# A change to a kernel

A Trainium2 kernel in raw Bass. Each change is traced through the code before it is run; then its result is given, and at the end why.

## The kernel

This version passes the check below. Parts that the changes do not touch are left out, as marked.

~~~python
from contextlib import ExitStack
import concourse.bass as bass
from concourse import mybir
class Item:
    def __init__(self, at, per, c, total):
        self.at, self.per, self.c, self.total = at, per, c, total
        self.index = c if at is None else at * per + c
    def of(self, ring, passes=0):
        slot = self.c % ring
        n = self.c // ring + passes * len(range(slot, self.total, ring))
        if self.at is not None:
            n = self.at * (self.per // ring) + n if self.per != ring else self.at + n
        return slot, n
    def last(self):
        return self.at is None and self.c == self.total - 1
def run_steps(eng, per_turn, stages):
    def events(turn):
        found = []
        for order, (lag, stage, items, total, lo, hi) in enumerate(stages):
            for j in range(items):
                i = turn * items + j - lag
                if lo <= i < hi:
                    found.append((j / items, order, i, i < 4 or i == total - 1))
        return sorted(found)
    def run(turn, at):
        for _, order, i, _ in events(turn):
            lag, stage, items, total, lo, hi = stages[order]
            if at is None:
                stage(Item(None, items, i, total))
            else:
                stage(Item(at, items, i - turn * items, total))
    first = min((s[0] + s[4]) // s[2] for s in stages)
    end = max(-(-(s[0] + s[5]) // s[2]) for s in stages)
    kinds = [([(p, o) for p, o, _, _ in events(t)], any(e[3] for e in events(t))) for t in range(first, end)]
    t = first
    while t < end:
        stretch = 1
        while t + stretch < end and not kinds[t - first][1] and kinds[t + stretch - first] == kinds[t - first]:
            stretch += 1
        if stretch >= 3 and t > 0:
            with eng.Fori(t, t + stretch) as at:
                run_at_loop(stages, events(t), t, at)
        else:
            for s in range(t, t + stretch):
                run(s, None)
        t += stretch
def run_at_loop(stages, found, turn, at):
    for _, order, i, _ in found:
        lag, stage, items, total, lo, hi = stages[order]
        stage(Item(at, items, i - turn * items, total))
def gnn_kernel(nc, x, src, dst, edge_attr, w0, b0, g0, be0, w1, b1, g1, be1, mw1, mb1, mw2, mb2, out):
# ... lines 52 to 56 left out
    N, D = x.shape
    E = src.shape[0]
    P, S = 128, 8
    BLOCK = P * S
    BLOCKS = -(-N // BLOCK)
    PADDED = BLOCKS * BLOCK
    TAIL_P = (N - (BLOCKS - 1) * BLOCK) // S
    U = 4
    GROUP = P * U
    GROUPS = -(-E // GROUP)
    PER_P = GROUPS * U
    TAIL_E = (E - (GROUPS - 1) * GROUP) // U
    WIDE = D + 1
    SPARE = PADDED
    COLS = BLOCKS * S
    HALF = COLS // 2
    EPS = 1e-5
    HS = S // 2 * D
    HB = BLOCK // 2
# ... lines 76 to 83 stand in the diff
                        for n, w in (("accum_d", D), ("accum_w", WIDE)))
    tables, accums, widths = (table_d, table_w, table_d), (accum_d, accum_w, accum_d), (D, WIDE, D)
    skip = nc.dram_tensor("skip", (PADDED, D), fp32, kind="Internal").ap()
    def rows(t, blk, parts=P):
        return t[ds(blk * BLOCK, parts * S), :].rearrange("(p s) d -> p (s d)", s=S)
    def wide(t, w):
        return t[:, 0:S * w].rearrange("p (s d) -> p s d", s=S)
    def row(v):
        return v.rearrange("(a d) -> a d", a=1)
    def block_parts(it):
        return TAIL_P if it.last() else P
    def edge_parts(it):
# ... lines 96 to 105 stand in the diff
    def four_back(it):
        return it.at is not None or it.c >= 4
    ctx = ExitStack()
    with ctx:
        def sb(name, shape, dt=fp32):
            return ctx.enter_context(nc.sbuf_tensor(name, shape, dt))
        def sbs(name, n, shape, dt=fp32):
            return [sb(f"{name}{i}_", shape, dt) for i in range(n)]
        def sem(name):
            return ctx.enter_context(nc.semaphore(name))
        def sems(name, n):
            return [sem(f"{name}{i}") for i in range(n)]
# ... lines 118 to 139 left out
        earliest = sb("earliest", [P, GROUPS, U])
# ... lines 141 to 154 left out
        before = sb("before", [P, U, GROUP], bf16)
# ... lines 156 to 163 left out
        got = sbs("got", 4, [P, U, WIDE])
        attr = sbs("attr", 2, [P, U, D])
        message = sbs("message", 2, [P, U, D])
        summed = sbs("summed", 2, [P, U, WIDE])
        x_in = sbs("x_in", 4, [P, S, D])
        a_in = sbs("a_in", 2, [P, S * WIDE])
        scaled = sbs("scaled", 2, [P, S * WIDE])
        turned = sbs("turned", 2, [D + 2, BLOCK])
        hidden = sbs("hidden", 2, [D + 1, BLOCK])
        tanhs = sbs("tanhs", 4, [P, S, D])
        normed = sbs("normed", 2, [P, S, D])
# ... lines 175 to 180 stand in the diff
        mean2, mdiff, m2sum, mdiff2, var, rstd, ln_a, ln_b = (
            sbs(n, 4, [P, S]) for n in ("mean2", "mdiff", "m2sum", "mdiff2", "var", "rstd", "ln_a", "ln_b"))
        stats_b = sbs("stats_b", 4, [P, S, 6])
        mean2_b, mdiff_b, m2sum_b, mdiff2_b, var_b, rstd_b, ln_b_b = (
            sbs(n + "_b", 4, [P, S]) for n in ("mean2", "mdiff", "m2sum", "mdiff2", "var", "rstd", "ln_b"))
# ... lines 186 to 190 left out
        edges_in = sem("edges_in")
        weights_in = sem("weights_in")
        spare_zeroed = sem("spare_zeroed")
        consts_ready = sem("consts_ready")
        fill = sem("fill")
        ones_ready = sem("ones_ready")
        index_ready = sem("index_ready")
        index_step = sem("index_step")
        tail_clear = sem("tail_clear")
        last_ready = sem("last_ready")
        left_in = sem("left_in")
        least_ready = sem("least_ready")
        least_turned = sem("least_turned")
        ahead_ready = sem("ahead_ready")
        w1_ready = sem("w1_ready")
        be0_w1 = sem("be0_w1")
        root_step = sem("root_step")
        hot_ready = sems("hot_ready", 2)
        hot_part_ready = sems("hot_part_ready", 2)
        part_taken = sems("part_taken", 2)
        hot_used = sems("hot_used", 2)
        deg_ready = sem("deg_ready")
        deg_root = sem("deg_root")
        newton_step = sem("newton_step")
        dis_ready = sem("dis_ready")
        begun = sem("begun")
        sp_begun = sem("sp_begun")
        c_in, c_scaled, c_turned, c_evicted, c_mm = (
            sems(n, 2) for n in ("c_in", "c_scaled", "c_turned", "c_evicted", "c_mm"))
        c_tanh, c_step, c_var, c_rstd, c_ab, c_applied, c_column, c_stored = (
            sems(n, 4) for n in ("c_tanh", "c_step", "c_var", "c_rstd", "c_ab", "c_applied", "c_column", "c_stored"))
        d_shifted, d_gained, d_summed, d_skip, d_skip_stored = (
            sems(n, 2) for n in ("d_shifted", "d_gained", "d_summed", "d_skip", "d_skip_stored"))
        d_x, d_step, d_var, d_rstd, d_ab, d_relu = (
            sems(n, 4) for n in ("d_x", "d_step", "d_var", "d_rstd", "d_ab", "d_relu"))
        m_stored = sems("m_stored", 4)
        m_turned, m_evicted, m_mm1, m_hidden, m_mm2, m_out = (
            sems(n, 2) for n in ("m_turned", "m_evicted", "m_mm1", "m_hidden", "m_mm2", "m_out"))
        e_row, e_same, e_rows, e_step, e_mm, e_summed, e_added, e_attr, e_sum, e_msg = (
            sems(n, 2) for n in ("e_row", "e_same", "e_rows", "e_step", "e_mm", "e_summed", "e_added", "e_attr",
                                 "e_sum", "e_msg"))
        e_src, e_got = sems("e_src", 4), sems("e_got", 4)
        def all_done(eng, ring_sems, total, passes, value):
            for j, s in enumerate(ring_sems):
                eng.wait_ge(s, value * passes * len(range(j, total, len(ring_sems))))
# ... lines 236 to 246 left out
        def _(sp):
            sp.wait_ge(tail_clear, 1)
# ... lines 249 to 254 left out
            sp.wait_ge(last_ready, 1)
            sp.dma_start(left_dst[1:P, :], last_dst[0:P - 1, :]).then_inc(left_in, 16)
            for tile, w, b in ((w0a, w0, b0), (mw2a, mw2, mb2)):
                sp.dma_start(tile[0:D, :], w).then_inc(weights_in, 16)
                sp.dma_start(tile[D:D + 1, :], row(b)).then_inc(weights_in, 16)
            sp.dma_start(w1s[:, :], w1).then_inc(weights_in, 16)
            sp.dma_start(w1a[D + 1:D + 2, :], row(b1)).then_inc(weights_in, 16)
            sp.dma_start(mw1s[:, :], mw1).then_inc(weights_in, 16)
            for tile, v in ((mb1s, mb1), (g0c, g0), (be0c, be0)):
                sp.dma_start(tile[:, :], v.rearrange("(d a) -> d a", a=1)).then_inc(weights_in, 16)
            for tile, v in ((gain1, g1), (shift1, be1)):
                sp.dma_start(tile[:, :], row(v).to_broadcast([P, D])).then_inc(weights_in, 16)
            sp.wait_ge(consts_ready, 1)
            for t, w in ((accum_d, D), (accum_w, WIDE)):
                sp.dma_start(t[SPARE:SPARE + GROUP, :].rearrange("(p u) d -> p (u d)", u=U),
# ... lines 270 to 282 stand in the diff
                    if r == 0 and lead != LEAD:
                        sp.wait_ge(e_rows[j], n)
                    edges = edge_parts(it) * U
                    sp.dma_start(dst_row[j][:, 0:edges],
                                 row(dst)[:, ds(it.index * GROUP, edges)].to_broadcast([P, edges])
                                 ).then_inc(e_row[j], 16)
                def load_attr(it):
                    j, n = it.of(2)
                    sp.wait_ge(e_sum[j], n)
                    parts = edge_parts(it)
                    sp.dma_start(attr[j][0:parts, :, :].rearrange("p u d -> p (u d)"),
# ... lines 294 to 300 stand in the diff
                def load_accum(it):
                    j, n = it.of(2, r)
                    if r < 2:
                        sp.wait_ge(c_scaled[j], n)
                    else:
                        last = Item(it.at, 2 * it.per, 2 * it.c - 3, 2 * BLOCKS)
                        if it.at is not None or it.c >= 2:
                            q, m = last.of(2)
                            sp.wait_ge(m_turned[q], m + 1)
                    sp.dma_start(a_in[j][:, 0:S * widths[r]], rows(accums[r], it.index)
                                 ).then_inc(c_in[j], 16)
                def load_early(it):
                    group_added(it)
                    load_accum(it)
                def load_late(it):
                    all_done(sp, e_added, GROUPS, r + 1, 16 * U)
                    load_accum(it)
                def load_x(it):
                    j, n = it.of(4)
                    if r == 1:
                        q, m = Item(it.at, it.per, it.c - 4, BLOCKS).of(2)
                        if it.at is not None or it.c >= 4:
                            sp.wait_ge(d_shifted[q], m + 1)
                        parts = block_parts(it)
                        sp.dma_start(x_in[j][0:parts, :, :].rearrange("p s d -> p (s d)"),
                                     rows(x, it.index, parts)).then_inc(d_x[j], 16)
                    else:
                        if it.at is not None or it.c >= 4:
                            q, m = Item(it.at, 2 * it.per, 2 * it.c - 7, 2 * BLOCKS).of(2)
                            sp.wait_ge(m_out[q], m + 1)
                        sp.dma_start(x_in[j][:, :, :].rearrange("p s d -> p (s d)"),
                                     rows(skip, it.index)).then_inc(d_x[j], 16)
                if r == 2:
                    all_done(sp, d_skip_stored, BLOCKS, 1, 16)
# ... lines 335 to 345 stand in the diff
            def stage(it):
                j, n = it.of(2)
                q, m = it.of(4, 1)
                eng.wait_ge(d_x[q], 16 * (m + 1))
                eng.wait_ge(d_summed[j], n)
                eng.tensor_tensor(shifted[j][:, :, :], x_in[q][:, :, :],
                                  shift1[:, :].unsqueeze(1).to_broadcast([P, S, D]), ALU.add
                                  ).then_inc(d_shifted[j], 1)
            return stage
        def add_skip(eng):
            def stage(it):
                j, n = it.of(2)
                q, m = it.of(4)
                eng.wait_ge(d_relu[q], m + 1)
                eng.wait_ge(d_skip_stored[j], 16 * n)
                eng.tensor_tensor(x_plus_h[j][:, :, :], x1[q][:, :, :], wide(h_out[q], D), ALU.add
                                  ).then_inc(d_skip[j], 1)
            return stage
        @block.gpsimd
        def _(pool):
            pool.memset(zeros[:, :], 0.0)
            pool.memset(neg_half[:, :], -0.5)
            pool.memset(ident[:, :], 0.0).then_inc(fill, 1)
# ... lines 369 to 376 stand in the diff
            def hot_parts(it):
                j, n = it.of(2)
                pool.wait_ge(hot_used[j], n)
                pool.wait_ge(part_taken[j], n + 1)
                pool.sem_inc(begun, 1)
                for u in range(U // 2, U):
                    last = pool.tensor_scalar(hot_part[j][:, u, :], count_up[:, 0:P], part_slot[j][:, u:u + 1], None,
                                              ALU.is_equal)
                last.then_inc(hot_part_ready[j], 1)
            pool.wait_ge(consts_ready, 1)
            run_steps(pool, 4, [groups(0, hot_parts)])
            def power(var_ready, var_t, rstd_t, rstd_ready, passes=0):
                def stage(it):
                    j, n = it.of(4, passes)
                    pool.wait_ge(var_ready[j], n + 1)
# ... lines 392 to 402 stand in the diff
                    j, n = it.of(2, r)
                    pool.wait_ge(e_summed[j], n + 1)
                    pool.wait_ge(e_rows[j], n + 1)
                    pool.wait_ge(e_added[1 - j], 16 * U * (n + j))
                    pool.sem_inc(begun, 1)
                    parts = edge_parts(it)
                    for u in range(U):
                        pool.indirect_dma_start(
                            out=accums[r][:, :],
                            out_offset=bass.IndirectOffsetOnAxis(ap=row_slot[j][0:parts, u:u + 1], axis=0),
                            in_=summed[j][0:parts, u, 0:widths[r]], in_offset=None, compute_op=ALU.add
                        ).then_inc(e_added[j], 16)
                def gather(it):
# ... lines 416 to 418 left out
                    parts = edge_parts(it)
                    for u in range(U):
                        pool.indirect_dma_start(
                            out=got[j][0:parts, u, 0:widths[r]], out_offset=None, in_=tables[r][:, :],
# ... lines 423 to 434 stand in the diff
        def _(dve):
            dve.memset(dst_i[:, PER_P - U:PER_P], PADDED)
            dve.memset(src_i[:, PER_P - U:PER_P], 0).then_inc(tail_clear, 1)
# ... lines 438 to 468 left out
            dve.scalar_tensor_tensor(out=first_sp[:, :], in0=rise[:, :, :].rearrange("p g u -> p (g u)"), scalar=0.0,
                                     in1=dst_sp[:, :], op0=ALU.not_equal, op1=ALU.mult).then_inc(index_ready, 1)
# ... lines 471 to 480 left out
            def one_hot(it):
                j, n = it.of(2)
                dve.wait_ge(hot_used[j], n)
                for u in range(U):
                    last = dve.tensor_scalar(hot_col[j][:, u, :], count_up[:, :], col_f[:, ds(it.index * U + u, 1)],
                                             None, ALU.is_equal)
                for u in range(U // 2):
                    last = dve.tensor_scalar(hot_part[j][:, u, :], count_up[:, 0:P],
                                             part_f[:, ds(it.index * U + u, 1)], None, ALU.is_equal)
                last.then_inc(hot_ready[j], 1)
            run_steps(dve, 4, [groups(0, one_hot)])
            dve.wait_ge(weights_in, 16 * 12)
            dve.tensor_scalar(w1a[0:D, :], w1s[:, :], g0c[:, :], None, ALU.mult).then_inc(w1_ready, 1)
            dve.wait_ge(be0_w1, 1)
            dve.tensor_copy(w1a[D:D + 1, :], ps_out[1][0:1, 0, 0:D]).then_inc(w1_ready, 1)
            dve.tensor_scalar(deg[:, :].rearrange("p (h c) -> p h c", h=2), ps_turn[:, :, 0:HALF], 1.0, None,
# ... lines 497 to 500 left out
            dve.tensor_tensor(newton[:, :], dis[:, :], dis[:, :], ALU.mult).then_inc(newton_step, 1)
            dve.wait_ge(newton_step, 2)
            dve.scalar_tensor_tensor(out=deg[:, :], in0=newton[:, :], scalar=-0.5, in1=deg[:, :],
                                     op0=ALU.mult, op1=ALU.mult).then_inc(newton_step, 1)
            dve.wait_ge(newton_step, 3)
            dve.scalar_tensor_tensor(out=dis[:, :], in0=deg[:, :], scalar=1.5, in1=dis[:, :],
                                     op0=ALU.add, op1=ALU.mult).then_inc(dis_ready, 1)
            def variance(st, m2, md, ms, md2, va, step, src_t, var_ready, passes=0):
# ... lines 509 to 516 stand in the diff
                    dve.tensor_tensor(m2[j][:, :], st[j][:, :, 1], st[j][:, :, 4], ALU.add)
                    dve.scalar_tensor_tensor(out=ms[j][:, :], in0=st[j][:, :, 2], scalar=EPS * D,
                                             in1=st[j][:, :, 5], op0=ALU.add, op1=ALU.add)
                    dve.wait_ge(s, 3 * n + 2)
                    dve.scalar_tensor_tensor(out=md2[j][:, :], in0=md[j][:, :], scalar=0.25, in1=md[j][:, :],
                                             op0=ALU.mult, op1=ALU.mult).then_inc(s, 1)
                    dve.wait_ge(s, 3 * n + 3)
# ... lines 524 to 530 stand in the diff
                var0(it)
            def scales0(it):
                j, n = it.of(4)
                dve.wait_ge(c_rstd[j], n + 1)
                dve.wait_ge(c_applied[j], n)
                dve.tensor_tensor(ln_a[j][:, :], rstd[j][:, :], dis[:, ds(it.index * S, S)], ALU.mult
                                  ).then_inc(c_ab[j], 1)
                dve.wait_ge(c_ab[j], 2 * n + 1)
                dve.scalar_tensor_tensor(out=ln_b[j][:, :], in0=mean2[j][:, :], scalar=-0.5, in1=ln_a[j][:, :],
                                         op0=ALU.mult, op1=ALU.mult).then_inc(c_ab[j], 1)
            def apply0(it):
# ... lines 542 to 555 stand in the diff
                    dve.wait_ge(e_mm[j], n)
                    parts = edge_parts(it)
                    for u in range(U):
                        last = dve.tensor_scalar(same[j][0:parts, u, 0:parts * U], dst_row[j][0:parts, 0:parts * U],
                                                 dst_f[0:parts, ds(it.index * U + u, 1)], None, ALU.is_equal)
                    last.then_inc(e_same[j], 1)
                def choose(it):
                    j, n = it.of(2)
                    parts = edge_parts(it)
                    for u in range(U):
                        last = dve.scalar_tensor_tensor(
# ... lines 567 to 569 left out
                    last.then_inc(e_step[j], 1)
# ... lines 571 to 584 left out
                def add_attr(it):
# ... lines 586 to 589 left out
                    dve.wait_ge(e_mm[j], n + 2 * len(range(j, GROUPS, 2)))
                    parts = edge_parts(it)
# ... lines 592 to 596 left out
                stages = [groups(-2, compare)]
# ... lines 598 to 602 left out
                def scale(it):
# ... lines 604 to 610 left out
                def stats1(it):
# ... lines 612 to 614 left out
                def root(it):
                    j, n = it.of(4, r + 1)
                    done = it.index * ROOT_OPS
# ... lines 618 to 626 left out
                    for k in range(3):
# ... lines 628 to 634 left out
                        last = dve.scalar_tensor_tensor(out=to, in0=gap[:, :], scalar=1.5, in1=y,
                                                        op0=ALU.add, op1=ALU.mult)
                        last.then_inc(root_step if k < 2 else c_rstd[j], 1)
                def scales1(it):
                    j, n = it.of(4, r + 1)
                    dve.wait_ge(c_rstd[j], n + 1)
                    dve.wait_ge(c_applied[j], n)
                    if r == 1:
                        dve.tensor_scalar(ln_a[j][:, :], rstd[j][:, :], 1.0, None, ALU.mult).then_inc(c_ab[j], 1)
                    else:
                        dve.tensor_tensor(ln_a[j][:, :], rstd[j][:, :], dis[:, ds(it.index * S, S)], ALU.mult
                                          ).then_inc(c_ab[j], 1)
                    dve.wait_ge(c_ab[j], 2 * n + 1)
                    dve.scalar_tensor_tensor(out=ln_b[j][:, :], in0=mean2[j][:, :], scalar=-0.5, in1=ln_a[j][:, :],
                                             op0=ALU.mult, op1=ALU.mult).then_inc(c_ab[j], 1)
                def column(it):
                    j, n = it.of(4)
                    _, m = it.of(4, r + 1)
                    dve.wait_ge(c_stored[j], 32 * m)
                    dve.tensor_scalar(wide(h_out[j], WIDE)[:, :, D], dis[:, ds(it.index * S, S)], 1.0, None,
                                      ALU.mult).then_inc(c_column[j], 1)
                def gain(it):
                    j, n = it.of(2)
                    q, m = it.of(4, r + 1)
                    dve.wait_ge(c_applied[q], m + 1)
# ... lines 660 to 664 left out
                def residual(it):
# ... lines 666 to 669 left out
                    k, o = Item(it.at, it.per, it.c - 4, BLOCKS).of(2)
                    if it.at is not None or it.c >= 4:
                        dve.wait_ge(d_skip[k], o + 1)
                    dve.tensor_tensor(x1[q][:, :, :], gained[j][:, :, :], shifted[j][:, :, :], ALU.add
                                      ).then_inc(d_summed[j], 1)
                    dve.wait_ge(d_summed[j], n + 1)
                    var2(it)
                def scales2(it):
                    j, n = it.of(4)
                    dve.wait_ge(d_rstd[j], n + 1)
                    dve.wait_ge(d_relu[j], n)
                    dve.scalar_tensor_tensor(out=ln_b_b[j][:, :], in0=mean2_b[j][:, :], scalar=-0.5,
                                             in1=rstd_b[j][:, :], op0=ALU.mult, op1=ALU.mult).then_inc(d_ab[j], 1)
                def finish(it):
                    h, n = it.of(2)
                    b = Item(it.at, it.per // 2, it.c // 2, BLOCKS)
                    j, m = b.of(4)
                    dve.wait_ge(m_mm2[h], n + 1)
                    if h == 0:
                        dve.wait_ge(d_x[j], 16 * (b.of(4, 2)[1] + 1))
                        dve.wait_ge(m_stored[j], 16 * m)
                    dve.scalar_tensor_tensor(
# ... lines 692 to 712 stand in the diff
        def _(act):
            act.wait_ge(index_step, 2)
            def take_parts(it):
                j, n = it.of(2)
                act.wait_ge(hot_part_ready[j], n)
                act.copy(part_slot[j][:, :], part_f[:, ds(it.index * U, U)]).then_inc(part_taken[j], 1)
            run_steps(act, 4, [groups(0, take_parts)])
            act.wait_ge(deg_ready, 1)
            act.activation(newton[:, :], deg[:, :], ACT.Sqrt).then_inc(deg_root, 1)
            def relu0(it):
                j, n = it.of(4)
                act.wait_ge(c_tanh[j], n + 1)
# ... lines 725 to 731 stand in the diff
            def store0(it):
                j, n = it.of(4)
# ... lines 734 to 742 stand in the diff
                    if it.at is not None or it.c >= 4:
                        q, m = Item(it.at, it.per, it.c - 4, GROUPS).of(2, r)
                        act.wait_ge(e_mm[q], m + 1)
                    act.copy(src_slot[j][:, :], src_i[:, ds(it.index * U, U)]).then_inc(e_src[j], 1)
                def evict_sums(it):
# ... lines 748 to 750 left out
                    parts = edge_parts(it)
                    act.copy(summed[j][0:parts, :, 0:widths[r]],
                             ps_sum[0:parts, j, 0:U * widths[r]].rearrange("p (u d) -> p u d", u=U)
                             ).then_inc(e_summed[j], 1)
                stages = [groups(-1, evict_sums), groups(-4, take_src)]
                def evict(it):
# ... lines 757 to 762 left out
                def tanh(it):
# ... lines 764 to 766 left out
                    act.wait_ge(c_applied[q], m)
                    act.activation(tanhs[q][:, :, :].rearrange("p (h s) d -> p h (s d)", h=2),
                                   ps_out[j][:, :, 0:HS], ACT.Tanh).then_inc(c_tanh[q], 1)
                def apply(it):
                    q, m = it.of(4, r + 1)
                    act.wait_ge(c_ab[q], 2 * m + 2)
# ... lines 773 to 776 left out
                    else:
                        act.wait_ge(c_stored[q], 32 * m)
                        to = wide(h_out[q], WIDE)
                    for i in range(S):
                        last = act.activation(to[:, i, 0:D], tanhs[q][:, i, :], ACT.Identity,
                                              bias=ln_b[q][:, i:i + 1], scale=ln_a[q][:, i:i + 1])
                    last.then_inc(c_applied[q], 1)
                def apply2(it):
                    q, m = it.of(4)
                    _, m_both = it.of(4, r + 1)
                    act.wait_ge(d_ab[q], m + 1)
                    act.wait_ge(c_stored[q], 32 * m_both)
                    if it.at is not None or it.c >= 4:
                        k, o = Item(it.at, it.per, it.c - 4, BLOCKS).of(2)
                        act.wait_ge(d_skip[k], o + 1)
                    for i in range(S):
                        last = act.activation(wide(h_out[q], D)[:, i, :], x1[q][:, i, :], ACT.Relu,
                                              bias=ln_b_b[q][:, i:i + 1], scale=rstd_b[q][:, i:i + 1])
                    last.then_inc(d_relu[q], 1)
                def store(it):
                    q, m = it.of(4)
                    if r == 1:
                        act.wait_ge(d_relu[q], m + 1)
                    else:
                        act.wait_ge(c_applied[q], it.of(4, r + 1)[1] + 1)
                        act.wait_ge(c_column[q], m + 1)
                    for t in (tables[r + 1], accums[r + 1]):
                        act.dma_start(rows(t, it.index), h_out[q][:, 0:S * widths[r + 1]]).then_inc(c_stored[q], 16)
                def store_skip(it):
# ... lines 806 to 809 left out
                def evict_last(it):
# ... lines 811 to 815 left out
                def hide(it):
# ... lines 817 to 820 left out
                    act.activation(hidden[j][0:D, h * HB:(h + 1) * HB], ps_out[0][0:D, h, :],
                                   ACT.Relu, bias=mb1s[:, :]).then_inc(m_hidden[h], 1)
                def store_out(it):
                    k, o = Item(it.at, 2 * it.per, 2 * it.c + 1, 2 * BLOCKS).of(2)
                    j, n = it.of(4)
                    act.wait_ge(m_out[k], o + 1)
# ... lines 827 to 838 stand in the diff
            rounds(act, one_round)
        @block.tensor
        def _(pe):
# ... lines 842 to 844 left out
            def count(it):
# ... lines 846 to 849 left out
                parts = edge_parts(it)
                for u in range(U):
                    for h in range(2):
                        last = pe.matmul(ps_turn[:, h, 0:HALF], hot_part[j][0:parts, u, :],
                                         hot_col[j][0:parts, u, h * HALF:(h + 1) * HALF],
                                         start=first and u == 0, stop=it.last() and u == U - 1)
                last.then_inc(hot_used[j], 1)
            run_steps(pe, 4, [groups(0, count)])
            pe.wait_ge(weights_in, 16 * 12)
            pe.matmul(ps_out[1][0:1, 0, 0:D], be0c[:, :], w1s[:, :], start=True, stop=True).then_inc(be0_w1, 1)
# ... lines 860 to 866 stand in the diff
                    pe.wait_ge(e_same[j], n + 1)
                    if r == 2:
                        pe.wait_ge(e_msg[j], it.of(2)[1] + 1)
# ... lines 870 to 874 left out
                    parts, w = edge_parts(it), widths[r]
                    for i in range(U):
                        for u in range(U):
                            last = pe.matmul(
# ... lines 879 to 881 left out
                    last.then_inc(e_mm[j], 1)
                def turn(it):
# ... lines 884 to 887 left out
                    for i in range(S):
                        last = pe.transpose(ps_turn[0:w, i // 4, (i % 4) * P:(i % 4 + 1) * P],
                                            wide(scaled[j], w)[:, i, :], ident[:, :])
                    last.then_inc(c_turned[j], 1)
                def project(it):
# ... lines 893 to 896 left out
                    if it.at is not None or it.c >= 2:
                        pe.wait_ge(c_tanh[k], o + 1)
                    for i in range(S):
                        last = pe.matmul(ps_out[j][:, i // 4, (i % 4) * D:(i % 4 + 1) * D],
                                         turned[j][0:w + 1, i * P:(i + 1) * P], (w0a, w1a)[r][:, :],
                                         start=True, stop=True)
                    last.then_inc(c_mm[j], 1)
                def turn_last(it):
                    j, h, n = half(it)
                    _, m = Item(it.at, it.per // 2, it.c // 2, BLOCKS).of(2, r)
                    pe.wait_ge(c_in[j], 16 * (m + 1))
                    pe.wait_ge(m_evicted[h], n)
                    for i in range(S // 2):
                        last = pe.transpose(ps_turn[0:D, h, i * P:(i + 1) * P],
                                            wide(a_in[j], D)[:, h * S // 2 + i, :], ident[:, :])
                    last.then_inc(m_turned[h], 1)
                def hide_mm(it):
# ... lines 914 to 918 left out
                def project_last(it):
# ... lines 920 to 922 left out
                    for i in range(S // 2):
                        c = h * HB + i * P
                        last = pe.matmul(ps_out[1][:, h, i * D:(i + 1) * D], hidden[j][:, c:c + P], mw2a[:, :],
                                         start=True, stop=True)
# ... lines 927 to 935 stand in the diff
        'L0_gnn_b1', 'L0_gnn_g1', 'L0_gnn_be1', 'L1_gnn_W1', 'L1_gnn_b1', 'L1_gnn_W2', 'L1_gnn_b2']
def kernel(**inputs):
    import numpy as np
    import concourse.bacc as bacc
# ... lines 940 to 942 left out
    for name in _INS:
        a = np.ascontiguousarray(inputs[name])
        arrays[f"in_{name}"] = a
        args.append(nc.dram_tensor(f"in_{name}", a.shape, mybir.dt.from_np(a.dtype), kind="ExternalInput").ap())
    x = inputs["x"]
    args.append(nc.dram_tensor("out_0", x.shape, mybir.dt.float32, kind="ExternalOutput").ap())
    gnn_kernel(nc, *args)
    return run_bass_kernel_spmd(nc, [arrays], core_ids=[0]).results[0]["out_0"]
~~~

## The check

Each version is built for the chip and then run in the instruction-level simulator with its race detector on. The run must end, and the outputs must be finite and agree with the reference within bounds. A version can fail by a data race, a semaphore race, a deadlock, NaN or inf, wrong values, a read of memory that it has not written, or a refusal by the build. The simulator fills memory that was never written with NaN and refuses most reads of bytes that still belong to an earlier tile. The race detector takes semaphore waits and drains, with what follows from them, as order. Queue order serves between TensorE's matmuls and transposes, except in the row-tile case below; on another engine it does not order a compute instruction's write after an earlier compute instruction's read, whatever the distance. It also counts as data races, when nothing orders them, two engines on one PSUM bank and 32-partition quadrant, reads included; two matmuls from different row tiles of one tiling mode into one bank and quadrant; and two Pool instructions in which different Q7 cores both read or both write the same 16 partitions, the cores being counted from each operand's start partition. A wait on an engine's compute instruction covers its earlier compute instructions. Most reads of SBUF or PSUM bytes last written under another tensor's name are refused, padding included.

## Change 1, to the kernel above

~~~diff
--- before.py
+++ after.py
@@ -76,8 +76,10 @@
     ROOT_GUESS = 0x5F3759DF
     ROOT_OPS = 10
     LEAD = 26
+    FASTER = 76
+    FIRST_FAST = FASTER - LEAD - 3
     assert TAIL_P * S == N - (BLOCKS - 1) * BLOCK and TAIL_E * U == E - (GROUPS - 1) * GROUP
-    assert HALF <= 512 and U * WIDE <= 512 and LEAD % 2 == 0 and LEAD < GROUPS
+    assert HALF <= 512 and U * WIDE <= 512 and LEAD % 2 == 0 and LEAD < FASTER < GROUPS and FASTER % 4 == 0
     table_d, table_w = (nc.dram_tensor(n, (PADDED, w), fp32, kind="Internal").ap()
                         for n, w in (("table_d", D), ("table_w", WIDE)))
     accum_d, accum_w = (nc.dram_tensor(n, (PADDED + GROUP, w), fp32, kind="Internal").ap()
@@ -96,10 +98,24 @@
         return TAIL_E if it.last() else P
     def groups(lag, stage):
         return (lag, stage, 4, GROUPS, 0, GROUPS)
-    def blocks(lag, stage, lo=0, hi=BLOCKS):
-        return (lag, stage, 4, BLOCKS, max(lo, 0), max(hi, 0))
-    def halves(lag, stage):
-        return (lag, stage, 8, 2 * BLOCKS, 0, 2 * BLOCKS)
+    def behind(r, lead):
+        z = lead + 4
+        fast = lead == LEAD and r != 1
+        def at_step(d, k):
+            return max(0, k - z - d + (max(0, k - FASTER) if fast else 0))
+        def make(d, stage, lo, hi, per_block, split):
+            items, total, lag = 4 * per_block, per_block * BLOCKS, per_block * z + d
+            if not fast:
+                return [(lag, stage, items, total, lo, hi)]
+            return [(lag, stage, items, total, lo, min(split, hi)),
+                    (2 * per_block * FASTER - split, stage, 2 * items, total, max(split, lo), hi)]
+        def blocks(d, stage, lo=0, hi=BLOCKS):
+            return make(d, stage, lo, hi, 1, FASTER - z - d)
+        def halves(d, stage):
+            return make(d, stage, 0, 2 * BLOCKS, 2, 2 * (FASTER - z) - d)
+        return blocks, halves, at_step
+    def first_blocks(lag, stage):
+        return (lag, stage, 8, BLOCKS, 0, BLOCKS)
     def half(it):
         h, n = it.of(2)
         return it.c // 2 % 2, h, n
@@ -175,6 +191,7 @@
         gained = sbs("gained", 2, [P, S, D])
         shifted = sbs("shifted", 2, [P, S, D])
         x1 = sbs("x1", 4, [P, S, D])
+        x_ring = x_in + x1
         h_out = sbs("h_out", 4, [P, S * WIDE])
         x_plus_h = sbs("x_plus_h", 2, [P, S, D])
         stats = sbs("stats", 4, [P, S, 6])
@@ -270,13 +287,14 @@
                              zeros[:, 0:U * w]).then_inc(spare_zeroed, 16)
             def load_x0(it):
                 j, n = it.of(4)
-                sp.wait_ge(c_applied[j], n)
+                if it.at is not None or it.c >= 8:
+                    sp.wait_ge(c_applied[j], n - 1)
                 parts = block_parts(it)
-                sp.dma_start(x_in[j][0:parts, :, :].rearrange("p s d -> p (s d)"),
+                sp.dma_start(x_ring[it.of(8)[0]][0:parts, :, :].rearrange("p s d -> p (s d)"),
                              rows(x, it.index, parts)).then_inc(d_x[j], 16)
-            run_steps(sp, 4, [blocks(0, load_x0)])
+            run_steps(sp, 8, [first_blocks(0, load_x0)])
             def one_round(r, lead):
-                z = lead + 4
+                blocks, halves, at_step = behind(r, lead)
                 def load_row(it):
                     j, n = it.of(2, r)
                     sp.wait_ge(e_same[j], n)
@@ -294,7 +312,10 @@
                                  edge_attr[ds(it.index * GROUP, parts * U), :].rearrange("(p u) d -> p (u d)", u=U)
                                  ).then_inc(e_attr[j], 16)
                 def group_added(it):
-                    g = Item(it.at, it.per, it.c + lead, GROUPS)
+                    if it.per == 8:
+                        g = Item(it.at, it.per // 2, (it.c - FIRST_FAST) // 2 + FASTER - 3, GROUPS)
+                    else:
+                        g = Item(it.at, it.per, it.c + lead, GROUPS)
                     j, n = g.of(2, r)
                     sp.wait_ge(e_added[j], 16 * U * (n + 1))
                     sp.sem_inc(sp_begun, 1)
@@ -335,11 +356,12 @@
                 stages = [groups(-3, load_row)]
                 if r == 2:
                     stages.append(groups(-3, load_attr))
-                stages += [blocks(z - 1, load_early, 0, GROUPS - lead), blocks(z - 1, load_late, GROUPS - lead)]
+                over = at_step(-1, GROUPS + 3)
+                stages += blocks(-1, load_early, 0, over) + blocks(-1, load_late, over)
                 if r == 1:
-                    stages.append(blocks(z + 5, load_x))
+                    stages += blocks(5, load_x)
                 if r == 2:
-                    stages.append(blocks(z, load_x))
+                    stages += blocks(0, load_x)
                 run_steps(sp, 4, stages)
             rounds(sp, one_round)
         def shift_x(eng):
@@ -369,8 +391,10 @@
             pool.iota(count_up[:, :], [[1, COLS]], base=0, channel_multiplier=0, allow_small_or_imprecise_dtypes=True)
             pool.iota(place[:, :], [[1, GROUP]], base=0, channel_multiplier=-U, allow_small_or_imprecise_dtypes=True)
             pool.iota(spare_f[:, :], [[P, U]], base=SPARE, channel_multiplier=1, allow_small_or_imprecise_dtypes=True)
-            pool.iota(earliest[:, :, :], [[BLOCK, GROUPS], [0, U]], base=-LEAD * BLOCK, channel_multiplier=0,
-                      allow_small_or_imprecise_dtypes=True)
+            pool.iota(earliest[:, 0:FASTER - 3, :], [[BLOCK, FASTER - 3], [0, U]], base=-LEAD * BLOCK,
+                      channel_multiplier=0, allow_small_or_imprecise_dtypes=True)
+            pool.iota(earliest[:, FASTER - 3:GROUPS, :], [[2 * BLOCK, GROUPS - FASTER + 3], [0, U]],
+                      base=FIRST_FAST * BLOCK, channel_multiplier=0, allow_small_or_imprecise_dtypes=True)
             pool.wait_ge(fill, 1)
             pool.affine_select(out=ident[:, :], in_=ident[:, :], compare_op=ALU.not_equal, fill=1.0,
                                base=0, pattern=[[-1, P]], channel_multiplier=1).then_inc(consts_ready, 1)
@@ -392,11 +416,11 @@
                     pool.tensor_tensor(rstd_t[j][:, :], var_t[j][:, :], neg_half[:, :].to_broadcast([P, S]),
                                        ALU.pow).then_inc(rstd_ready[j], 1)
                 return stage
-            run_steps(pool, 4, [blocks(0, power(c_var, var, rstd, c_rstd))])
+            run_steps(pool, 8, [first_blocks(0, power(c_var, var, rstd, c_rstd))])
             pool.wait_ge(spare_zeroed, 32)
             all_done(pool, c_stored, BLOCKS, 1, 32)
             def one_round(r, lead):
-                z = lead + 4
+                blocks, halves, at_step = behind(r, lead)
                 if r > 0:
                     all_done(pool, c_stored, BLOCKS, r + 1, 32)
                 def scatter(it):
@@ -423,12 +447,13 @@
                             in_offset=bass.IndirectOffsetOnAxis(ap=src_slot[j][0:parts, u:u + 1], axis=0)
                         ).then_inc(e_got[j], 16)
                 stages = [groups(0, scatter), groups(-3, gather)]
-                if r < 2:
-                    stages.append(blocks(z + 5, power(c_var, var, rstd, c_rstd, r + 1), GROUPS - z - 5 if r == 0 else 0))
+                if r == 0:
+                    stages += blocks(5, power(c_var, var, rstd, c_rstd, 1), at_step(5, FASTER))
                 if r == 1:
-                    late = GROUPS - z
-                    stages += [blocks(z + 7, shift_x(pool), late), blocks(z + 11, add_skip(pool), late),
-                               blocks(z + 9, power(d_var, var_b, rstd_b, d_rstd))]
+                    late = at_step(0, GROUPS)
+                    stages += blocks(5, power(c_var, var, rstd, c_rstd, 2))
+                    stages += blocks(7, shift_x(pool), late) + blocks(11, add_skip(pool), late)
+                    stages += blocks(9, power(d_var, var_b, rstd_b, d_rstd))
                 run_steps(pool, 4, stages)
             rounds(pool, one_round)
         @block.vector
@@ -509,8 +534,9 @@
                 def stage(it):
                     j, n = it.of(4, passes)
                     s = step[j]
+                    rows_in = src_t[it.of(len(src_t))[0]]
                     for i in range(S):
-                        last = dve.bn_stats(st[j][:, i, :], src_t[j][:, i, :])
+                        last = dve.bn_stats(st[j][:, i, :], rows_in[:, i, :])
                     last.then_inc(s, 1)
                     dve.wait_ge(s, 3 * n + 1)
                     dve.tensor_tensor(md[j][:, :], st[j][:, :, 1], st[j][:, :, 4], ALU.subtract).then_inc(s, 1)
@@ -524,7 +550,7 @@
                     dve.scalar_tensor_tensor(out=va[j][:, :], in0=ms[j][:, :], scalar=1.0 / D, in1=md2[j][:, :],
                                              op0=ALU.mult, op1=ALU.add).then_inc(var_ready[j], 1)
                 return stage
-            var0 = variance(stats, mean2, mdiff, m2sum, mdiff2, var, c_step, x_in, c_var)
+            var0 = variance(stats, mean2, mdiff, m2sum, mdiff2, var, c_step, x_ring, c_var)
             def stats0(it):
                 j, n = it.of(4)
                 dve.wait_ge(d_x[j], 16 * (n + 1))
@@ -542,14 +568,14 @@
                 j, n = it.of(4)
                 dve.wait_ge(c_ab[j], 2 * n + 2)
                 for i in range(S // 2):
-                    last = dve.tensor_scalar(tanhs[j][:, i, :], x_in[j][:, i, :], ln_a[j][:, i:i + 1],
+                    last = dve.tensor_scalar(tanhs[j][:, i, :], x_ring[it.of(8)[0]][:, i, :], ln_a[j][:, i:i + 1],
                                              ln_b[j][:, i:i + 1], ALU.mult, ALU.add)
                 last.then_inc(c_tanh[j], 1)
             dve.wait_ge(dis_ready, 1)
             dve.wait_ge(index_ready, U + 2)
-            run_steps(dve, 4, [blocks(2, scales0), blocks(0, stats0), blocks(2, apply0)])
+            run_steps(dve, 8, [first_blocks(2, scales0), first_blocks(0, stats0), first_blocks(2, apply0)])
             def one_round(r, lead):
-                z = lead + 4
+                blocks, halves, at_step = behind(r, lead)
                 def compare(it):
                     j, n = it.of(2, r)
                     dve.wait_ge(e_row[j], 16 * (n + 1))
@@ -692,21 +718,17 @@
                         out=h_out[j][:, h * HS:(h + 1) * HS], in0=ps_out[1][:, h, 0:HS], scalar=0.0,
                         in1=x_in[j][:, :, :].rearrange("p s d -> p (s d)")[:, h * HS:(h + 1) * HS],
                         op0=ALU.max, op1=ALU.add).then_inc(m_out[h], 1)
-                if r == 2:
-                    stages.append(halves(2 * z + 5, finish))
+                if r == 0:
+                    stages += blocks(0, scale) + blocks(6, scales1)
+                    stages += blocks(5, root, 0, at_step(5, FASTER))
+                    stages += blocks(6, column) + blocks(4, stats1)
+                elif r == 1:
+                    early = at_step(0, GROUPS)
+                    stages += blocks(0, scale) + blocks(6, scales1) + blocks(8, gain)
+                    stages += blocks(7, shift_x(dve), 0, early) + blocks(10, scales2)
+                    stages += blocks(11, add_skip(dve), 0, early) + blocks(4, stats1) + blocks(8, residual)
                 else:
-                    stages += [blocks(z, scale), blocks(z + 6, scales1)]
-                    if r == 0:
-                        stages.append(blocks(z + 5, root, 0, GROUPS - z - 5))
-                    if r == 1:
-                        early = GROUPS - z
-                        stages += [blocks(z + 8, gain), blocks(z + 7, shift_x(dve), 0, early),
-                                   blocks(z + 10, scales2), blocks(z + 11, add_skip(dve), 0, early)]
-                    else:
-                        stages.append(blocks(z + 6, column))
-                    stages.append(blocks(z + 4, stats1))
-                    if r == 1:
-                        stages.append(blocks(z + 8, residual))
+                    stages += halves(5, finish)
                 run_steps(dve, 4, stages)
             rounds(dve, one_round)
         @block.scalar
@@ -725,7 +747,7 @@
                 act.wait_ge(c_ab[j], 2 * n + 2)
                 act.wait_ge(c_stored[j], 32 * n)
                 for i in range(S // 2, S):
-                    act.activation(wide(h_out[j], D)[:, i, :], x_in[j][:, i, :], ACT.Relu,
+                    act.activation(wide(h_out[j], D)[:, i, :], x_ring[it.of(8)[0]][:, i, :], ACT.Relu,
                                    bias=ln_b[j][:, i:i + 1], scale=ln_a[j][:, i:i + 1])
                 act.activation(h_out[j][:, 0:HS], tanhs[j][:, 0:S // 2, :].rearrange("p s d -> p (s d)"), ACT.Relu
                                ).then_inc(c_applied[j], 1)
@@ -734,9 +756,9 @@
                 act.wait_ge(c_applied[j], n + 1)
                 for t in (table_d, accum_d):
                     act.dma_start(rows(t, it.index), h_out[j][:, 0:S * D]).then_inc(c_stored[j], 16)
-            run_steps(act, 4, [blocks(3, store0), blocks(2, relu0)])
+            run_steps(act, 8, [first_blocks(3, store0), first_blocks(2, relu0)])
             def one_round(r, lead):
-                z = lead + 4
+                blocks, halves, at_step = behind(r, lead)
                 def take_src(it):
                     j, n = it.of(4, r)
                     act.wait_ge(e_got[j], 16 * U * n)
@@ -827,12 +849,12 @@
                     parts = block_parts(it)
                     act.dma_start(rows(out, it.index, parts), h_out[j][0:parts, 0:S * D]).then_inc(m_stored[j], 16)
                 if r == 0:
-                    stages += [blocks(z + 8, store), blocks(z + 1, evict), blocks(z + 7, apply), blocks(z + 3, tanh)]
+                    stages += blocks(8, store) + blocks(1, evict) + blocks(7, apply) + blocks(3, tanh)
                 elif r == 1:
-                    stages += [blocks(z + 11, store), blocks(z + 1, evict), blocks(z + 7, apply),
-                               blocks(z + 3, tanh), blocks(z + 10, apply2), blocks(z + 12, store_skip)]
+                    stages += blocks(11, store) + blocks(1, evict) + blocks(7, apply) + blocks(3, tanh)
+                    stages += blocks(10, apply2) + blocks(12, store_skip)
                 else:
-                    stages += [blocks(z + 4, store_out), halves(2 * z + 1, evict_last), halves(2 * z + 3, hide)]
+                    stages += blocks(4, store_out) + halves(1, evict_last) + halves(3, hide)
                 run_steps(act, 4, stages)
                 if r == 2:
                     all_done(act, m_stored, BLOCKS, 1, 16)
@@ -860,7 +882,7 @@
             pe.wait_ge(w1_ready, 2)
             pe.wait_ge(ones_ready, 2)
             def one_round(r, lead):
-                z = lead + 4
+                blocks, halves, at_step = behind(r, lead)
                 def sums(it):
                     j, n = it.of(2, r)
                     q, m = it.of(4, r)
@@ -927,9 +949,9 @@
                     last.then_inc(m_mm2[h], 1)
                 stages = [groups(-1, sums)]
                 if r < 2:
-                    stages += [blocks(z + 1, turn), blocks(z + 2, project)]
+                    stages += blocks(1, turn) + blocks(2, project)
                 else:
-                    stages += [halves(2 * z, turn_last), halves(2 * z + 2, hide_mm), halves(2 * z + 4, project_last)]
+                    stages += halves(0, turn_last) + halves(2, hide_mm) + halves(4, project_last)
                 run_steps(pe, 4, stages)
             rounds(pe, one_round)
 _INS = ['x', 'src', 'dst', 'edge_attr_96', 'L0_gnn_W0', 'L0_gnn_b0', 'L0_gnn_g0', 'L0_gnn_be0', 'L0_gnn_W1',
~~~

### Trace

1. Hunks in order.
   - Constants: `FASTER = 76`, `FIRST_FAST = 76 - 26 - 3 = 47`, and a new assert.
   - `behind` replaces `blocks`/`halves`; for r 0 and 2 each block stage becomes a slow list and a fast list.
   - `first_blocks` takes 8 items per turn.
   - `x_ring = x_in + x1` gives 8 slots; no new SBUF.
   - `load_x0`: waits `c_applied[j]` at n-1, writes `x_ring`, increments `d_x`.
   - `group_added`: new group for `per == 8`.
   - `load_early`/`load_late`: boundary `over`.
   - Pool: `earliest` from two iotas; `power` runs from `at_step(5, FASTER)` in round 0.
   - `variance`, `apply0`, `relu0` read `x_ring`.
   - The DVE, ACT and PE stage lists are rewritten.

2. Item arithmetic with 8 items. Block 13 as at=1, c=5: `of(4)` gives slot 1, n = 1*2+1 = 3, and 13//4 = 3. `of(8)` gives slot 5, n = 1. A lagged stage has c=-2: slot 2, n = 2*at-1, which is right for block 8*at-2. For halves with 16 items, `it.c // 2 % 2` is unaffected by at, because 16/2 is even. The indices agree.

3. Slot reuse in `x_ring`. Block 8 (j=0, n=2) waits `c_applied[0] >= 1`, which is block 0. `relu0` increments `c_applied` after its reads of `x_ring`, having waited `c_tanh`, which follows DVE's `apply0` reads and the older `stats0` reads. So the load of block 8 overwrites slot 0 after every reader. Blocks 0 to 7 skip the wait and have fresh slots. A looped turn has t > 0, so its loads are at block 8 or later. The reuse is ordered.

4. The old wait at n also held back `stats0` of block c+4. Do the 4-deep rings now lack an order? On DVE, `scales0` and `apply0` of block c sit at position c+2, before `stats0` of c+4. `scales0(c)` waited `c_rstd`, so Pool has read `var[j]`, and the last variance operation, which reads `m2sum` and `mdiff2`, is finished. `apply0(c)` waited `c_ab[j] >= 2n+2`, so the reads of `mean2` and `rstd` are finished. The reads of `stats` precede the `s` increment waited by `3n+3`. `ln_a`, `ln_b` and `tanhs` of c+4 are written after `dve.wait_ge(c_applied[j], n)`. Pool's write of `rstd[j]` for c+4 waits a `c_var` increment issued after `scales0(c)`. Each ring keeps a wait of its own.

5. `d_x` has four semaphores for eight slots. Blocks 0 and 4 both increment `d_x[0]` by 16, both unwaited. Can `dve.wait_ge(d_x[0], 16)` be met partly by block 4? The Trainium skill's DMA page says yes on silicon: completion is not FIFO per issuing engine, and two DMAs in flight on one semaphore can fill the count early. That would be a semaphore race.

6. Does the check count that? The passing code gives a count. `weights_in` gets 6 increments from the three weight/bias pairs, 1 from `w1s`, 1 from `w1a`, 1 from `mw1s`, 3 from the column vectors and 2 from `gain1`, `shift1`: 14 DMAs, all on SP with no wait between. DVE and PE wait `weights_in, 16 * 12`, and DVE then reads `g0c` and `w1s`. That wait could equally be met in part by DMAs 13 and 14, and that version is accepted. So the checker evidently lets the earlier DMAs of one issuing queue supply the earlier counts. `load_x0` has the same form: all `d_x` increments of this phase come from SP, in block order, and block 0's wait at 16 is for the earlier DMA. On that evidence it is not reported, though it remains a hardware hazard and the main doubt here.

7. The last block loads only `TAIL_P` partitions. Its slot is x_in or x1; the remaining partitions hold a block loaded eight earlier under the same tensor name. With BLOCKS beyond 8 nothing unwritten is read. BLOCKS itself comes from left-out shapes.

8. x1 in round 1. `residual` writes x1 after round 1's sums, which depend on Pool's `all_done(pool, c_stored, BLOCKS, 1, 32)` before round 0. `c_stored` follows `c_applied`, so all first-phase reads of x1 are over. `d_x` in round 1 continues at `it.of(4, 1)`, matching one pass of loads.

9. Stage continuity, round 0, z = 30. For d=-1 the split is 47: block 46 is at position 46+29 = 75, block 47 at (47+152-47)/2 = 76, block 48 at 76.5. For d=0 the split is 46, and block 48 is at (48+106)/2 = 77. So stages keep their distance in blocks. For halves d=5 the split is 87: slow (87+65)/2 = 76, fast (87+304-87)/4 = 76. No jump, so the order of ring waits is kept.

10. Early loads against scatters. Block 46 waits group 72; blocks 47 and 48 wait (i-47)//2+73 = 73; block 49 waits 74. In a loop at*8 becomes at*4 groups, exact since 8 is even. `earliest`: group 72 has 46*1024, group 73 has 47*1024, group 74 has 49*1024. Group 74 may thus touch block 49 and up, and block 48 is read after group 73. The tables match. `over` = 2*GROUPS-99; its last early block 2*GROUPS-100 gives g = GROUPS-1, a real group. Whether `over` passes BLOCKS depends on shapes not printed.

11. Fallback: with another lead, `fast` is false, `at_step` is k-z-d, and `over` = GROUPS-lead as before; `it.per` stays 4.

12. `root` and `power` in round 0 meet at 76-30-5 = 41: DVE roots blocks 0 to 40, Pool takes 41 on. With that hi the fast part of `root` is 41 to 41, empty; so is the slow part of `power`. Could Pool's wait on `c_var` during scatters lock up? Block i's `stats1` on DVE is at d=4, before `power`, and needs only scatters which Pool issued before. No cycle. Pool's `rstd` write follows `c_var`, issued after `scales1` of i-4.

13. DVE, ACT and PE lists keep their order per round; round 1's lists equal the old ones, with `late` = GROUPS-z. The iotas fill `earliest` 0:73 and 73:GROUPS, disjoint and complete, before `consts_ready`.

14. Forecast: a pass. The riskiest new access is `stats0` reading `x_ring[0]` behind a `d_x[0]` that two loads share. On this check it is carried by SP's issue order, as `weights_in, 16 * 12` is among 14 DMAs. If the check does not grant that order, the first failure is a semaphore race on `d_x`.

Verdict before the run: it passes the check (chance of passing: 70 in 100).

### Result

The version failed with a semaphore race.

~~~text
SemaphoreRace: DVE (I-6921) waits for semaphore $183 d_x0 >= 16, which can be met by SP (I-74) (incremented it to 16) and also by SP (I-78) (incremented it to 32): on hardware the wait may pass after either.
~~~

## Trying a fix

Step 5 names the fault: `load_x0` issues blocks 0 and 4 unwaited, so either load of I-74 and I-78 can meet DVE's `d_x0 >= 16`. The repair must complete block c-4's load before issuing block c's; waiting on `d_x[j]` keeps eight slots and all counts.

~~~diff
--- before.py
+++ after.py
@@ -290,4 +290,5 @@
                 if it.at is not None or it.c >= 8:
                     sp.wait_ge(c_applied[j], n - 1)
+                sp.wait_ge(d_x[j], 16 * n)
                 parts = block_parts(it)
                 sp.dma_start(x_ring[it.of(8)[0]][0:parts, :, :].rearrange("p s d -> p (s d)"),
~~~

The increment to 32 is now issued only after the counted 16 has arrived, in looped turns too, since `n` is exact there. SP waits only for its own earlier loads, so no cycle forms. Counts of `d_x` in rounds 1 and 2 stay. ACT's `c_applied` increments are in order, so the wait at `n - 1` should hold. The remaining risk is a second fault in the fast round stages, some of whose bodies are left out. Chance of passing: 77 in 100.

The patched version passed the check.

The pass confirms that landing block c-4's load before issuing block c's closes the race, as a cure; the patched version was not run on a chip. It gives up overlap: at most four first-phase loads are in flight, though eight slots remain. The try's "must complete" is too strong, since one semaphore per slot would also serve. The forecast's "SP waits only for its own earlier loads" overlooks `sp.wait_ge(c_applied[j], n - 1)`, which follows ACT.

## Why change 1 failed

Between DMAs that each add 16 to one semaphore, an increment that a wait did not count is safe only if ordered after that wait or after the increments it counted. Before the change, `sp.wait_ge(c_applied[j], n)` kept each load behind the readers of the block four earlier, hence behind their wait.

A chip is exposed too: the Trainium skill's DMA page reports measured stale partitions on trn2, in another program, when two DMAs in flight shared a semaphore. This kernel was not run on one.

The trace in hindsight. Step 6 went wrong. Step 5 had the fault, with the right rule and the right pair. Step 6 dismissed it by counting "6 increments from the three weight/bias pairs" and 14 DMAs on `weights_in`. The loop reads `((w0a, w0, b0), (mw2a, mw2, mb2))`: two pairs, 4 DMAs. With `w1s`, `w1a` and `mw1s` (3), the columns `mb1s`, `g0c`, `be0c` (3), and `gain1`, `shift1` (2), the total is 12. So `weights_in, 16 * 12` waits for every increment and no later DMA can supply it. The inference that the check grants issue order on a queue had no basis. A count at odds with the passing code's 12 was the sign to recount.

Step 14 repeats "among 14 DMAs" and so ranks the fault only as a fallback. Steps 3 and 4 hold for the data rings, but neither those buffer orders nor the slot count protect a semaphore shared by two open loads.

To carry over. When a ring of DMA buffers is deepened, check that no two loads now in flight increment one semaphore whose wait expects only the first. Before using another semaphore as a precedent, recount its increments.
